# Rescheduling of the Perceiver block: longer unrolled cross-attention head, later Q projections, moved first gate/up splits, earlier first-expert down-weight splits and an earlier down-projection start

A Trainium2 kernel in raw Bass, reviewed for correctness before it was run.

## The reference

~~~python
import numpy as np
import jax
import jax.numpy as jnp
def _softmax(x, axis=-1):
    return jax.nn.softmax(x, axis=axis)
def _gelu(x):
    return jax.nn.gelu(x, approximate=True)
def _silu(x):
    return jax.nn.silu(x)
def _sigmoid(x):
    return jax.nn.sigmoid(x)
def _layernorm(x, axis=-1, eps=1e-05):
    m = jnp.mean(x, axis=axis, keepdims=True)
    v = jnp.var(x, axis=axis, keepdims=True)
    return (x - m) / jnp.sqrt(v + eps)
def _scatter_add(tgt, idx, src, axis=0):
    return tgt.at[idx].add(src)
def _segment_sum(src, seg, n):
    return jax.ops.segment_sum(src, seg, n)
kernel_name = 'mk_perceiver_d1_seqx_r2_4ba89f'
def setup_inputs(seed: int=0):
    np.random.seed(seed)
    _w = jnp.asarray
    def _rec_inputs():
        import jax
        import jax.numpy as jnp
        _rk = jax.random.key(seed)
        x = -0.000125 + 0.9999 * jax.random.normal(jax.random.fold_in(_rk, 1), (2, 512, 512), jnp.float32)
        _lenS = 512 - jax.random.randint(jax.random.fold_in(_rk, 7), (2,), 0, max(1, 512 // 4) + 1, jnp.int32)
        _lenS2 = 8192 - jax.random.randint(jax.random.fold_in(_rk, 8), (2,), 0, max(1, 8192 // 4) + 1, jnp.int32)
        _ctx_1024P = jax.random.normal(jax.random.fold_in(_rk, 11), (2, 16, 512), jnp.float32)
        _ctx_1024c = jax.random.dirichlet(jax.random.fold_in(_rk, 511), 0.3 * jnp.ones((16,), jnp.float32), (2, 8192))
        _ctx_1024t = jnp.einsum('bsk,bkd->bsd', _ctx_1024c, _ctx_1024P)
        _ctx_1024t = _ctx_1024t * jax.lax.rsqrt(jnp.mean(jnp.square(_ctx_1024t)) + 1e-12) * 0.953939
        ctx_1024 = -1.78809e-06 + 0.0312453 * (_ctx_1024t + 0.3 * jax.random.normal(jax.random.fold_in(_rk, 611), (2, 8192, 512), jnp.float32))
        return (x, ctx_1024)
    x, ctx_1024 = _rec_inputs()
    def _L0_xattn_setup():
        import jax, jax.numpy as jnp
        import numpy as np
        E, T, H, F = (16, 1024, 512, 2048)
        key = jax.random.key(seed)
        kx, k1, k2, k3 = jax.random.split(key, 4)
        s = 1.0 / np.sqrt(H)
        return {'x': jax.random.normal(kx, (E, T, H), dtype=jnp.float32), 'w1': jax.random.normal(k1, (E, F, H), dtype=jnp.float32) * s, 'v1': jax.random.normal(k2, (E, F, H), dtype=jnp.float32) * s, 'w2': jax.random.normal(k3, (E, F, H), dtype=jnp.float32) * s}
    _L0_xattn_all = _L0_xattn_setup()
    _L0_xattn_in = {k: v for k, v in _L0_xattn_all.items() if k in ()}
    del _L0_xattn_all
    def _L0_attn_setup():
        import jax, jax.numpy as jnp
        import numpy as np
        DIM = 512
        DIM_HEAD = 64
        HEADS = 8
        INNER = DIM_HEAD * HEADS
        SCALE = DIM_HEAD ** (-0.5)
        COS_SCALE = 1.0
        def layer_norm(x, w, b, eps=1e-05):
            mu = jnp.mean(x, axis=-1, keepdims=True)
            var = jnp.var(x, axis=-1, keepdims=True)
            return (x - mu) * jax.lax.rsqrt(var + eps) * w + b
        key = jax.random.key(seed)
        ks = jax.random.split(key, 6)
        x = jax.random.normal(ks[0], (4, 1024, DIM), dtype=jnp.float32)
        Wq = jax.random.normal(ks[1], (DIM, INNER), dtype=jnp.float32) * DIM ** (-0.5)
        Wkv = jax.random.normal(ks[2], (DIM, 2 * DIM_HEAD), dtype=jnp.float32) * DIM ** (-0.5)
        Wo = jax.random.normal(ks[3], (INNER, DIM), dtype=jnp.float32) * INNER ** (-0.5)
        norm_w = jnp.ones((DIM,), jnp.float32)
        norm_b = jnp.zeros((DIM,), jnp.float32)
        out_norm_w = jnp.ones((DIM,), jnp.float32)
        out_norm_b = jnp.zeros((DIM,), jnp.float32)
        return {'x': x, 'Wq': Wq, 'Wkv': Wkv, 'Wo': Wo, 'norm_w': norm_w, 'norm_b': norm_b, 'out_norm_w': out_norm_w, 'out_norm_b': out_norm_b}
    _L0_attn_all = _L0_attn_setup()
    _L0_attn_in = {k: v for k, v in _L0_attn_all.items() if k in ('Wq', 'Wkv', 'Wo', 'norm_w', 'norm_b', 'out_norm_w', 'out_norm_b')}
    del _L0_attn_all
    def _L0_ffn_setup():
        import jax, jax.numpy as jnp
        import numpy as np
        JITTER_EPS = 0.01
        NEG_INF = -jnp.inf
        def sparsemixer_eval(scores, jitter_eps):
            m1 = jnp.max(scores, axis=-1, keepdims=True)
            ind1 = jnp.argmax(scores, axis=-1)
            factor1 = jnp.maximum(jnp.abs(scores), m1)
            mask1 = jax.lax.stop_gradient((m1 - scores) / factor1 > 2.0 * jitter_eps)
            gates1 = jax.nn.softmax(jnp.where(mask1, NEG_INF, scores), axis=-1)
            mult1 = jnp.take_along_axis(gates1, ind1[:, None], axis=-1)[:, 0]
            E = scores.shape[-1]
            onehot1 = ind1[:, None] == jnp.arange(E)[None, :]
            masked_scores = jnp.where(onehot1, NEG_INF, scores)
            m2 = jnp.max(masked_scores, axis=-1, keepdims=True)
            ind2 = jnp.argmax(masked_scores, axis=-1)
            factor2 = jnp.maximum(jnp.abs(scores), m2)
            mask2 = jax.lax.stop_gradient((m2 - scores) / factor2 > 2.0 * jitter_eps)
            gates2 = jax.nn.softmax(jnp.where(mask2, NEG_INF, masked_scores), axis=-1)
            mult2 = jnp.take_along_axis(gates2, ind2[:, None], axis=-1)[:, 0]
            multiplier = jnp.stack([mult1, mult2], axis=-1)
            selected = jnp.stack([ind1, ind2], axis=-1)
            return (multiplier, selected)
        key = jax.random.key(seed)
        k0, k1, k2, k3, k4 = jax.random.split(key, 5)
        B, S, H, F, E = (2, 512, 512, 1024, 8)
        scale = 0.02
        return {'hidden_states': jax.random.normal(k0, (B, S, H), dtype=jnp.float32), 'router_w': jax.random.normal(k1, (E, H), dtype=jnp.float32) * scale, 'w_gate': jax.random.normal(k2, (E, F, H), dtype=jnp.float32) * scale, 'w_up': jax.random.normal(k3, (E, F, H), dtype=jnp.float32) * scale, 'w_down': jax.random.normal(k4, (E, H, F), dtype=jnp.float32) * scale}
    _L0_ffn_all = _L0_ffn_setup()
    _L0_ffn_in = {k: v for k, v in _L0_ffn_all.items() if k in ('router_w', 'w_gate', 'w_up', 'w_down')}
    del _L0_ffn_all
    return {'x': x, 'ctx_1024': ctx_1024, 'L0_attn_Wq': _L0_attn_in['Wq'], 'L0_attn_Wkv': _L0_attn_in['Wkv'], 'L0_attn_Wo': _L0_attn_in['Wo'], 'L0_attn_norm_w': _L0_attn_in['norm_w'], 'L0_attn_norm_b': _L0_attn_in['norm_b'], 'L0_attn_out_norm_w': _L0_attn_in['out_norm_w'], 'L0_attn_out_norm_b': _L0_attn_in['out_norm_b'], 'L0_ffn_router_w': _L0_ffn_in['router_w'], 'L0_ffn_w_gate': _L0_ffn_in['w_gate'], 'L0_ffn_w_up': _L0_ffn_in['w_up'], 'L0_ffn_w_down': _L0_ffn_in['w_down']}
def reference(x, ctx_1024, L0_attn_Wq, L0_attn_Wkv, L0_attn_Wo, L0_attn_norm_w, L0_attn_norm_b, L0_attn_out_norm_w, L0_attn_out_norm_b, L0_ffn_router_w, L0_ffn_w_gate, L0_ffn_w_up, L0_ffn_w_down):
    import jax
    import jax.numpy as jnp
    def _L0_xattn_ref(x, w1, v1, w2):
        import jax, jax.numpy as jnp
        import numpy as np
        E, T, H, F = (16, 1024, 512, 2048)
        x1 = jnp.einsum('eth,efh->etf', x, w1)
        x2 = jnp.einsum('eth,efh->etf', x, v1)
        h = jax.nn.gelu(x1, approximate=True) * x2
        return jnp.einsum('etf,efh->eth', h, w2)
    def _L0_attn_ref(x, Wq, Wkv, Wo, norm_w, norm_b, out_norm_w, out_norm_b):
        import jax, jax.numpy as jnp
        import numpy as np
        DIM = 512
        DIM_HEAD = 64
        HEADS = 8
        INNER = DIM_HEAD * HEADS
        SCALE = DIM_HEAD ** (-0.5)
        COS_SCALE = 1.0
        def layer_norm(x, w, b, eps=1e-05):
            mu = jnp.mean(x, axis=-1, keepdims=True)
            var = jnp.var(x, axis=-1, keepdims=True)
            return (x - mu) * jax.lax.rsqrt(var + eps) * w + b
        b, n, _ = x.shape
        xn = layer_norm(x, norm_w, norm_b)
        q = xn @ Wq
        kv = xn @ Wkv
        k, v = (kv[..., :DIM_HEAD], kv[..., DIM_HEAD:])
        q = q.reshape(b, n, HEADS, DIM_HEAD).transpose(0, 2, 1, 3) * SCALE
        sim = jnp.einsum('bhid,bjd->bhij', q, k) * COS_SCALE
        attn = jax.nn.softmax(sim.astype(jnp.float32), axis=-1).astype(sim.dtype)
        out = jnp.einsum('bhij,bjd->bhid', attn, v)
        out = out.transpose(0, 2, 1, 3).reshape(b, n, INNER)
        out = out @ Wo
        return layer_norm(out, out_norm_w, out_norm_b)
    def _L0_ffn_ref(hidden_states, router_w, w_gate, w_up, w_down):
        import jax, jax.numpy as jnp
        import numpy as np
        JITTER_EPS = 0.01
        NEG_INF = -jnp.inf
        def sparsemixer_eval(scores, jitter_eps):
            m1 = jnp.max(scores, axis=-1, keepdims=True)
            ind1 = jnp.argmax(scores, axis=-1)
            factor1 = jnp.maximum(jnp.abs(scores), m1)
            mask1 = jax.lax.stop_gradient((m1 - scores) / factor1 > 2.0 * jitter_eps)
            gates1 = jax.nn.softmax(jnp.where(mask1, NEG_INF, scores), axis=-1)
            mult1 = jnp.take_along_axis(gates1, ind1[:, None], axis=-1)[:, 0]
            E = scores.shape[-1]
            onehot1 = ind1[:, None] == jnp.arange(E)[None, :]
            masked_scores = jnp.where(onehot1, NEG_INF, scores)
            m2 = jnp.max(masked_scores, axis=-1, keepdims=True)
            ind2 = jnp.argmax(masked_scores, axis=-1)
            factor2 = jnp.maximum(jnp.abs(scores), m2)
            mask2 = jax.lax.stop_gradient((m2 - scores) / factor2 > 2.0 * jitter_eps)
            gates2 = jax.nn.softmax(jnp.where(mask2, NEG_INF, masked_scores), axis=-1)
            mult2 = jnp.take_along_axis(gates2, ind2[:, None], axis=-1)[:, 0]
            multiplier = jnp.stack([mult1, mult2], axis=-1)
            selected = jnp.stack([ind1, ind2], axis=-1)
            return (multiplier, selected)
        B, S, H = hidden_states.shape
        E = router_w.shape[0]
        x = hidden_states.reshape(-1, H)
        T = x.shape[0]
        logits = x @ router_w.T
        routing_weights, selected = sparsemixer_eval(logits, JITTER_EPS)
        tok = jnp.arange(T)
        dense_w = jnp.zeros((T, E), dtype=x.dtype)
        dense_w = dense_w.at[tok, selected[:, 0]].add(routing_weights[:, 0])
        dense_w = dense_w.at[tok, selected[:, 1]].add(routing_weights[:, 1])
        out = jnp.zeros_like(x)
        for e in range(E):
            h = jax.nn.silu(x @ w_gate[e].T) * (x @ w_up[e].T)
            out = out + dense_w[:, e:e + 1] * (h @ w_down[e].T)
        return out.reshape(B, S, H)
    x = x + _L0_xattn_ref(_layernorm(x, axis=-1), ctx_1024, ctx_1024, ctx_1024)
    x = x + _L0_attn_ref(_layernorm(x, axis=-1), L0_attn_Wq, L0_attn_Wkv, L0_attn_Wo, L0_attn_norm_w, L0_attn_norm_b, L0_attn_out_norm_w, L0_attn_out_norm_b)
    x = x + _L0_ffn_ref(_layernorm(x, axis=-1), L0_ffn_router_w, L0_ffn_w_gate, L0_ffn_w_up, L0_ffn_w_down)
    return x
_drawn_inputs = setup_inputs
def setup_inputs(seed=0):
    import zlib
    import numpy as np
    out = dict(_drawn_inputs(seed))
    spreads = {'L0_attn_norm_w': (1.0, 0.6),
     'L0_attn_norm_b': (0.0, 0.8),
     'L0_attn_out_norm_w': (1.0, 0.6),
     'L0_attn_out_norm_b': (0.0, 0.8)}
    factors = {'L0_attn_Wq': 8.0,
     'L0_ffn_router_w': 8.0,
     'L0_ffn_w_gate': 8.0,
     'L0_ffn_w_up': 8.0,
     'L0_ffn_w_down': 8.0}
    for name, (base, spread) in spreads.items():
        noise = np.random.default_rng([zlib.crc32(name.encode()), seed]).standard_normal(out[name].shape)
        drawn = base * np.exp(spread * noise) if base else spread * noise
        out[name] = jnp.asarray(drawn.astype(out[name].dtype))
    for name, factor in factors.items():
        out[name] = (out[name] * factor).astype(out[name].dtype)
    return out
~~~

## The kernel before

This version passed the check below.

Parts that the change does not touch are left out, as marked.

~~~python
from contextlib import ExitStack
import concourse.bass as bass
from concourse import mybir
F32 = mybir.dt.float32
F32R = mybir.dt.float32r
ALU = mybir.AluOpType
ACT = mybir.ActivationFunctionType
AX_X = mybir.AxisListType.X
P = 128
EPS = 1e-5
JITTER = 2.0 * 0.01
LOWEST = -3.0e38
def build(nc, x, ctxN_in, ctxT_in, Wq, Wkv, Wo, norm_w, norm_b, out_norm_w, out_norm_b, routerT, gate_upT, downT, out):
    B, S, D = x.shape
    L = ctxN_in.shape[1]
    E, NF = gate_upT.shape[:2]
    DH = Wkv.shape[1] // 2
    HEADS = Wq.shape[1] // DH
    SCALE = float(DH) ** -0.5
    KD = D // P
    NT = B * S // P
    TB = NT // B
    NC = L // P
    T = B * S
    PAIRS = HEADS // 2
    UNITS = HEADS * TB
    assert B == 2 and D == 512 and S == 512 and DH == 64 and KD == TB and NC % 4 == 0 and NF == 8
    SLOTS = 5
    HEAD_STEPS = 8
    x_dram = x.rearrange("b (t p) d -> p (b t) d", p=P)
    out_dram = out.rearrange("b (t p) d -> p (b t) d", p=P)
    ctxN_pairs = ctxN_in.rearrange("b (j u p) d -> (b j) p u d", u=2, p=P)
    with ExitStack() as top:
        def sem(name):
            return top.enter_context(nc.semaphore(name))
        def sb(scope, name, shape, dt=F32):
            return scope.enter_context(nc.sbuf_tensor(name, shape, dt))
        def split_sb(scope, name, shape):
            return sb(scope, name + "_hi", shape, F32R), sb(scope, name + "_lo", shape, F32R)
        bank = [top.enter_context(nc.psum_tensor(f"bank{i}", [P, 512], F32)) for i in range(8)]
        TURN = bank[0:2]
        X1, ACC = bank[2:4], bank[4:8]
        SIM, HEAD_OUT = bank[2:4] + bank[6:7], bank[4:6]
        K_BANK, V_BANK = (bank[0], bank[7]), (bank[1], bank[6])
        Q_BANK = ((bank[2], bank[4], bank[5], bank[7]), (bank[7], bank[4], bank[5], bank[7]))
        NORM_BANKS = ((bank[7], bank[5], bank[7], bank[6]), (bank[7], bank[6], bank[7], bank[6]))
        Y_OF = (bank[2:4] + bank[0:2], bank[0:2] + bank[6:8])
        GATE, UP, DOWN_OUT = bank[2:4], bank[4:6], bank[6:8]
        x_res = sb(top, "x_res", [P, NT, D])
        xT_hi, xT_lo = split_sb(top, "xT", [P, KD, T])
        xn = sb(top, "xn", [P, TB, D])
        ident = sb(top, "ident", [P, P])
        rank = sb(top, "rank", [P, E])
        neg_half = sb(top, "neg_half", [P, TB])
        rw_raw = sb(top, "rw_raw", [P, KD, E])
        rw = sb(top, "rw", [P, KD, 2, E], F32R)
        NORMS = ("a", "b", "b2", "c", "y")
        stats = {n: sb(top, f"stats_{n}", [P, NT, 6]) for n in NORMS}
# ... lines 59 to 77 left out
        hid = sb(top, "hid", [P, 2, S])
        wo_raw = sb(top, "wo_raw", [P, KD, D])
        y_sb = wo_raw
        down_raw = wo_raw
        w1 = ExitStack()
        wkv_raw = sb(w1, "wkv_raw", [P, KD, 2 * DH])
        wq_hi, wq_lo = split_sb(w1, "wq", [P, KD, D])
        wkv_hi, wkv_lo = split_sb(w1, "wkv", [P, KD, 2 * DH])
        w1.close()
        gu_raw = sb(top, "gu_raw", [P, 2, 2, KD, P])
        guT_hi, guT_lo = split_sb(top, "guT", [P, 2, 2, KD, P])
        ab = ExitStack()
        w_raw = sb(ab, "w_raw", [P, KD, D])
        nw_row = sb(ab, "nw_row", [P, D])
        nb_row = sb(ab, "nb_row", [P, D])
        ow_row = sb(ab, "ow_row", [P, D])
        ob_row = sb(ab, "ob_row", [P, D])
        wo_hi, wo_lo = split_sb(ab, "wo", [P, KD, D])
        a_ = ExitStack()
        ctxT_raw = sb(a_, "ctxT_raw", [P, 2, KD, 2 * P])
        ctxN_raw = sb(a_, "ctxN_raw", [P, 2, 2, D])
        ctxT_hi, ctxT_lo = split_sb(a_, "ctxT", [P, 2, KD, P])
        ctxN_hi, ctxN_lo = split_sb(a_, "ctxN", [P, 2, D])
        hidT_hi, hidT_lo = split_sb(a_, "hidT", [P, 2, S])
        a_.close()
        b_ = ExitStack()
        probT_hi, probT_lo = split_sb(b_, "probT", [P, 2, KD, S])
        prob = sb(b_, "prob", [P, SLOTS, S])
        q_o = sb(b_, "q_o", [P, PAIRS, 2, S], F32R)
        kT_hi, kT_lo = split_sb(b_, "kT", [P, S])
        vT = activated[:, 0, :]
        vp_hi, vp_lo = split_sb(b_, "vp", [P, TB, 3, DH])
        neg_max = sb(b_, "neg_max", [P, B * UNITS])
        row_sum = sb(b_, "row_sum", [P, B * UNITS])
        row_inv = sb(b_, "row_inv", [P, B * UNITS])
        b_.close()
        ab.close()
        c_ = ExitStack()
        dnT_hi, dnT_lo = split_sb(c_, "dnT", [P, NF, D])
        hT_hi, hT_lo = split_sb(c_, "hT", [P, NF, T])
        c_.close()
        const_ready = sem("const_ready")
# ... lines 120 to 154 left out
        gate_done, up_done, silu_done, act_done = sem("gate_done"), sem("up_done"), sem("silu_done"), sem("act_done")
        hT_hi_done, hT_lo_done = sem("hT_hi_done"), sem("hT_lo_done")
        down_done, weight_picked, combined = sem("down_done"), sem("weight_picked"), sem("combined")
        stored = sem("stored")
        def f32(ap):
            return ap.bitcast(F32)
        def quarters(b):
            return b[:, :].rearrange("p (c q) -> p c q", c=4)
        def tile_cols(t):
            return slice(t * P, (t + 1) * P)
        USES = 1 + PAIRS
        LOS = 2 + 2 * PAIRS
        def split_to(p):
            return 2 + 2 * (p + 1)
        TURN_LAG, SPLIT_LAG = 5, 4
        OUT_LAG = SPLIT_LAG + TB + 2
        PIPE = UNITS + OUT_LAG
        def pair_out(u):
            w = u - OUT_LAG + 1
            return w // (2 * TB) if w >= 0 and w % (2 * TB) == 2 * TB - 1 else None
        ADD_AT, B_STAT_AT, B_FIRST_AT, B2_STAT_AT, B2_SHIFT_AT, B_BIAS_AT = 0, 3, 9, 10, 17, 21
        Y_STAT_AT, Y_SHIFT_AT, Y_ADD_AT, C_STAT_AT, C_NORM_AT = 3, 10, 15, 16, 26
        X_BIAS_AT = 22
        TURN_AT = (26, 30)
        Q_AT = {1: 2, 2: 7, 3: 15}
        KV_AT = 36
        def tile_at(u, first, every):
            t = (u - first) // every
            return t if u >= first and (u - first) % every == 0 and t < TB else None
        ADD_ORDER = (2, 0, 1, 3)
        def q_at(u):
            return [p for p in Q_AT if Q_AT[p] == u]
        def group(n, g):
            if n == "a":
                return (range(0, TB // 2), range(TB // 2, TB), range(TB, NT))[g]
            return range(TB * g, TB * g + TB)
        def hidden_order(e_first):
            return [(c, s) for s in range(2) for c in range(NF)] if e_first else [(c, s) for c in range(NF) for s in range(2)]
        NORM_TURN, LOGITS_AT, ROUTE_AT = NF - 1, NF, NF + 1
        CTX_TURN = ({5: (TB, TB + 1), 6: (TB + 2, TB + 3)}, {6: (0, 1), 7: (2, 3)})
        def landed_at(g):
            return 16 * (g // 4 + 1)
        block = top.enter_context(nc.Block())
        @block.sync
        def _(sp):
            def load_ctx(j, s):
                sp.dma_start(ctxT_raw[:, s], ctxT_in[bass.ds(j, 1)].rearrange("a p c f -> p (a c) f")).then_inc(ctxT_loaded[s], 16)
                sp.dma_start(ctxN_raw[:, s], ctxN_pairs[bass.ds(j, 1)].rearrange("a p u d -> p (a u) d")).then_inc(ctxN_loaded[s], 16)
            for t in range(TB):
                sp.dma_start(x_res[:, t, :], x_dram[:, t, :]).then_inc(x_loaded[t], 16)
            load_ctx(0, 0)
            sp.dma_start(x_res[:, TB:NT, :], x_dram[:, TB:NT, :]).then_inc(x_rest_loaded, 16)
            load_ctx(1, 1)
            sp.dma_start(w_raw[:], Wq.rearrange("(c p) n -> p c n", p=P)).then_inc(w_loaded, 16)
            sp.dma_start(wo_raw[:], Wo.rearrange("(c p) n -> p c n", p=P)).then_inc(w_loaded, 16)
            sp.dma_start(wkv_raw[:], Wkv.rearrange("(c p) n -> p c n", p=P)).then_inc(w_loaded, 16)
            for row, w in ((nw_row, norm_w), (nb_row, norm_b), (ow_row, out_norm_w), (ob_row, out_norm_b)):
                sp.dma_start(row[:], w.rearrange("(a d) -> a d", a=1).broadcast_to([P, D])).then_inc(small_loaded, 16)
            sp.dma_start(rw_raw[:], routerT.rearrange("(c p) e -> p c e", p=P)).then_inc(small_loaded, 16)
            with sp.Fori(1, B * NC // 4) as i:
# ... lines 215 to 224 left out
            def load_down(e, k, first=False):
                if not first:
                    sp.wait_ge(dnT_lo_done, NF * e + 2 * k - 2)
                sp.dma_start(down_raw[:, 2 * (k % 2):2 * (k % 2) + 2, :],
                             downT_pairs[bass.ds(NF // 2 * e + k, 1)].rearrange("a p c d -> p (a c) d")).then_inc(down_loaded[k % 2], 16)
            sp.wait_ge(proj_done, USES * B)
            for m in range(NF):
                load_gate_up(m, m, m % 2, first=m < 2)
            sp.wait_ge(self_added, NT)
            for m in range(NF, 2 * NF):
                k = m - NF
                load_gate_up(k, m, m % 2)
                if k % 2 == 0:
                    load_down(0, k // 2, first=k < 4)
            with sp.Fori(1, E) as e:
                for c in range(NF):
                    load_gate_up(NF * e + c, NF * e + (NF + c), c % 2)
                    if c % 2 == 0:
                        load_down(e, c // 2)
# ... lines 244 to 248 left out
        def _(pool):
# ... lines 250 to 265 left out
            def weight_lo(k):
                pool.wait_ge(w_hi_done, k + 1)
                raw, hi, lo = ((w_raw, wq_hi, wq_lo), (wo_raw, wo_hi, wo_lo))[k // KD]
                c = k % KD
                nc.gpsimd.tensor_tensor(lo[:, c, :], raw[:, c, :], f32(hi[:, c, :]), ALU.subtract).then_inc(w_lo_done, 1)
                if k == 2 * KD - 1:
                    pool.wait_ge(w_hi_done, 2 * KD + 1)
                    nc.gpsimd.tensor_tensor(wkv_lo[:], wkv_raw[:], f32(wkv_hi[:]), ALU.subtract).then_inc(w_lo_done, 1)
            power("a", 0)
# ... lines 275 to 309 left out
            for b in range(B):
                for u in range(UNITS):
                    v = UNITS * b + u
                    pool.wait_ge(inv_done, v + 1)
                    p = prob[:, v % SLOTS, :]
# ... lines 315 to 328 left out
        def _(act):
# ... lines 330 to 350 left out
            def weight_hi(k):
                if k == 0:
                    act.wait_ge(w_loaded, 48)
                raw, hi = ((w_raw, wq_hi), (wo_raw, wo_hi))[k // KD]
                c = k % KD
                nc.scalar.activation(hi[:, c, :], raw[:, c, :], ACT.Copy).then_inc(w_hi_done, 1)
                if k == 2 * KD - 1:
                    nc.scalar.activation(wkv_hi[:], wkv_raw[:], ACT.Copy).then_inc(w_hi_done, 1)
            def cross_step(g, k, landed, ahead2=True, ahead1=True, first=False):
                if ahead2:
                    ctxT_hi_step(g + 2, k + 2, landed)
                if ahead1:
                    gelu_step(g + 1, k + 1, first)
                    hid_hi_step(g + 1, k + 1, first)
            for k in range(2):
                ctxT_hi_step(k, k, landed_at(k), first=True)
            gelu_step(0, 0, first=True)
            hid_hi_step(0, 0, first=True)
            for b in range(B):
                g0 = b * NC
                for k in range(HEAD_STEPS):
                    for t in CTX_TURN[b].get(k, ()):
                        xT_hi_tile("ab"[b], t, TURN)
                    cross_step(g0 + k, k, landed_at(g0 + k + 2), first=(b == 0 and k == 0))
                    if b == 1:
                        weight_hi(k)
                with act.Fori(HEAD_STEPS // 4, NC // 4 - 1) as i:
                    for k in range(4):
                        cross_step(4 * i + (g0 + k), k, 16 * i + landed_at(g0 + k + 2))
                for k in range(NC - 4, NC):
                    last = b == B - 1
                    cross_step(g0 + k, k, landed_at(g0 + k + 2), ahead2=not last or k < NC - 2, ahead1=not last or k < NC - 1)
            def guT_hi_step(m, slot, landed, free=None):
                act.wait_ge(gu_loaded[slot], landed)
                if free is not None:
                    act.wait_ge(up_done, free)
                nc.scalar.activation(guT_hi[:, slot], gu_raw[:, slot], ACT.Copy).then_inc(guT_hi_done, 1)
            def k_hi(b):
                act.wait_ge(proj_done, USES * b + 1)
                ps = K_BANK[b]
                nc.scalar.activation(vT[DH:P, :], ps[DH:P, :], ACT.Copy).then_inc(vT_done, 1)
                for half in (slice(0, DH), slice(DH, P)):
                    nc.scalar.activation(kT_hi[half, :], ps[0:DH, :], ACT.Copy).then_inc(proj_hi_done, 1)
            def v_hi(b):
                act.wait_ge(v_turned, b + 1)
# ... lines 396 to 399 left out
            def q_hi(b, p, halves=(0, 1)):
                act.wait_ge(proj_done, USES * b + 2 + p)
                if b == 1:
                    if p < PAIRS - 1:
                        act.wait_ge(y_begun, 1)
                    else:
                        act.wait_ge(y_done, TB)
                for r in halves:
# ... lines 408 to 423 left out
            for b in range(B):
# ... lines 425 to 427 left out
                for u in range(PIPE):
                    v = UNITS * b + u
                    if 0 <= u - SPLIT_LAG < UNITS:
                        w, i, h = v - SPLIT_LAG, (u - SPLIT_LAG) % TB, (u - SPLIT_LAG) // TB
                        act.wait_ge(prob_turned, w + 1)
                        if HEADS * b + h >= 2:
                            act.wait_ge(pv_done, HEADS * b + h - 1)
                        nc.scalar.activation(probT_hi[:, h % 2, :, tile_cols(i)], quarters(TURN[w % 2]),
                                             ACT.Copy).then_inc(probT_hi_done, 1)
                    if u < UNITS:
                        act.wait_ge(max_done, v + 1)
                        if v >= SLOTS:
                            act.wait_ge(prob_turned, v - SLOTS + 1)
                        nc.scalar.activation(prob[:, v % SLOTS, :], SIM[u % 3][:, :], ACT.Exp,
                                             bias=neg_max[:, v:v + 1], accum_out=row_sum[:, v:v + 1]).then_inc(exp_done, 1)
                    t = tile_at(u, (B2_SHIFT_AT, Y_SHIFT_AT)[b] + 1, 1)
                    if t is not None and b == 0:
                        normalised("b2", TB + t, xn[:, t, :], b_scaled)
                    elif t is not None:
                        normalised("y", t, y_sb[:, t, :], y_scaled)
                    for r in range(2):
                        for p in q_at(u - r):
                            q_hi(b, p, (r,))
                    t = tile_at(u, TURN_AT[b], 2)
                    if t is not None:
                        xT_hi_tile("bc"[b], (TB, 0)[b] + t, NORM_BANKS[b])
                    p = pair_out(u)
                    if p is not None:
                        act.wait_ge(pv_done, HEADS * b + 2 * p + 2)
                        nc.scalar.activation(q_o[:, p, 0, :], HEAD_OUT[p % 2][:, :], ACT.Copy).then_inc(oT_hi_done, 1)
                    if b == 0 and u == KV_AT:
                        k_hi(1)
                    if b == 0 and u == PIPE - 1:
                        v_hi(1)
                    if b == 1 and u == UNITS:
                        nc.scalar.activation(rw[:, :, 0, :], rw_raw[:], ACT.Copy).then_inc(rw_hi_done, 1)
                        for m in range(2):
                            guT_hi_step(m, m, 16)
            def dnT_hi_step(e, c, landed, first):
                act.wait_ge(down_loaded[(c // 2) % 2], landed)
                if not first:
                    act.wait_ge(down_done, NT * e)
                nc.scalar.activation(dnT_hi[:, c, :], down_raw[:, c % 4, :], ACT.Copy).then_inc(dnT_hi_done, 1)
            def silu_step(n, v, first):
                act.wait_ge(gate_done, v + 1)
                if not first:
                    act.wait_ge(act_done, v - 1)
                nc.scalar.activation(activated[:, n % 2, :], GATE[n % 2][:, :], ACT.Silu).then_inc(silu_done, 1)
            def hT_hi_step(c, s, n, v):
                act.wait_ge(act_done, v + 1)
                nc.scalar.activation(hT_hi[:, c, s * S:(s + 1) * S], hid[:, n % 2, :], ACT.Copy).then_inc(hT_hi_done, 1)
            def expert(e, first, last):
                for n, (c, s) in enumerate(hidden_order(first)):
                    v = 2 * NF * e + n
                    k = n - NF if first else n // 2
                    if first and n == NORM_TURN:
                        for t in range(TB, NT):
                            xT_hi_tile("c", t, Y_OF[1])
                    if first:
                        guT_hi_step(n + 2, n % 2, 16 * (n // 2 + 2), n + 1)
                    if k >= 0 and (first or n % 2 == 0):
                        dnT_hi_step(e, k, 32 * e + 16 * (k // 4 + 1), first)
                    silu_step(n, v, first and n < 2)
                    hT_hi_step(c, s, n, v)
                    if not first and n % 2 == 1 and not (last and k + 2 >= NF):
                        guT_hi_step(NF * e + NF + k + 2, k % 2, 64 * e + 16 * (NF // 2 + k // 2 + 2), v + 1)
                    if first and n == ROUTE_AT + 3:
                        act.wait_ge(route_gap, 1)
                        nc.scalar.activation(r_exp[:], r_gap[:], ACT.Exp, scale=-1.0).then_inc(route_exp, 1)
            y_copy(1)
            expert(0, True, False)
            with act.Fori(1, E - 1) as e:
                expert(e, False, False)
            expert(E - 1, False, True)
        @block.vector
        def _(dve):
            V = nc.vector
            def stat_tile(n, src, t):
                V.bn_stats(stats[n][:, t, :], src).then_inc(norm_stat[n], 1)
            def stat_end(n, g):
                tiles = group(n, g)
                dve.wait_ge(norm_stat[n], tiles.start + tiles.stop)
                for t in tiles:
                    V.bn_aggr(mv[n][:, t, :], stats[n][:, t, :]).then_inc(norm_stat[n], 1)
                dve.wait_ge(norm_stat[n], 2 * tiles.stop)
                tiles = slice(tiles.start, tiles.stop)
                V.tensor_scalar_add(var_eps[n][:, tiles], mv[n][:, tiles, 1], EPS).then_inc(norm_var[n], 1)
            def shift_tiles(n, g):
                dve.wait_ge(norm_rstd[n], g + 1)
                tiles = slice(group(n, g).start, group(n, g).stop)
# ... lines 518 to 615 left out
            for b in range(B):
                g0 = b * NC
                if b == 1:
                    dve.wait_ge(cross_done, NC)
                    for t in range(TB):
                        xt = x_res[:, t, :]
                        V.tensor_tensor(xt, ACC[t][:, :], xt, ALU.add).then_inc(cross_added, 1)
                for k in range(HEAD_STEPS):
                    for t in CTX_TURN[b].get(k, ()):
                        xT_lo_tile("ab"[b], t, TURN)
                    cross_step(g0 + k, k, landed_at(g0 + k + 1), first=(b == 0 and k == 0))
                    (a_norm_part, b_norm_part)[b](k)
                with dve.Fori(HEAD_STEPS // 4, NC // 4 - 1) as i:
                    for k in range(4):
                        cross_step(4 * i + (g0 + k), k, 16 * i + landed_at(g0 + k + 1))
                for k in range(NC - 4, NC):
                    last = b == B - 1
                    cross_step(g0 + k, k, landed_at(g0 + k + 1), ahead2=not last or k < NC - 2, ahead1=not last or k < NC - 1)
            def guT_lo_step(m, slot):
                dve.wait_ge(guT_hi_done, m + 1)
                V.tensor_tensor(guT_lo[:, slot], gu_raw[:, slot], f32(guT_hi[:, slot]), ALU.subtract).then_inc(guT_lo_done, 1)
# ... lines 637 to 709 left out
            for b in range(B):
                if b == 1:
                    q_lo(1, 0)
                for u in range(PIPE):
                    v = UNITS * b + u
                    if u < UNITS:
                        dve.wait_ge(sim_done, v + 1)
                        V.tensor_reduce(neg_max[:, v:v + 1], SIM[u % 3][:, :], AX_X, ALU.max, negate=True).then_inc(max_done, 1)
                    if 0 <= u - 1 < UNITS:
                        dve.wait_ge(exp_done, v)
                        V.reciprocal(row_inv[:, v - 1:v], row_sum[:, v - 1:v]).then_inc(inv_done, 1)
                    if 0 <= u - SPLIT_LAG < UNITS:
                        w, i, h = v - SPLIT_LAG, (u - SPLIT_LAG) % TB, (u - SPLIT_LAG) // TB
                        dve.wait_ge(probT_hi_done, w + 1)
                        V.tensor_tensor(probT_lo[:, h % 2, :, tile_cols(i)], quarters(TURN[w % 2]),
                                        f32(probT_hi[:, h % 2, :, tile_cols(i)]), ALU.subtract).then_inc(probT_lo_done, 1)
                    (b_behind, c_behind)[b](u)
                    for r in range(2):
                        for p in q_at(u - 1 - r):
                            q_lo(b, p, (r,))
                    t = tile_at(u, TURN_AT[b] + 1, 2)
                    if t is not None:
                        xT_lo_tile("bc"[b], (TB, 0)[b] + t, NORM_BANKS[b])
                    p = pair_out(u - 1)
                    if p is not None:
                        dve.wait_ge(oT_hi_done, PAIRS * b + p + 1)
                        V.tensor_tensor(q_o[:, p, 1, :], HEAD_OUT[p % 2][:, :], f32(q_o[:, p, 0, :]),
                                        ALU.subtract).then_inc(oT_lo_done, 1)
                    if b == 0 and u == KV_AT:
                        k_lo(1)
                    if b == 1 and u == UNITS:
                        dve.wait_ge(rw_hi_done, 1)
                        V.tensor_tensor(rw[:, :, 1, :], rw_raw[:], f32(rw[:, :, 0, :]), ALU.subtract).then_inc(rw_lo_done, 1)
                        for m in range(2):
                            guT_lo_step(m, m)
                if b == 0:
                    v_lo(1)
            def over_experts(ap):
                return ap.unsqueeze(2).broadcast_to([P, NT, E])
            def route_parts():
                step = [0]
                def then(ins):
                    step[0] += 1
                    ins.then_inc(route_step, 1)
                    dve.wait_ge(route_step, step[0])
                first, second = 0, 1
                magnitude, limit, cand, others, rest = r_tmp
                ranks = rank[:].unsqueeze(1).broadcast_to([P, NT, E])
                dve.wait_ge(logits_turned, 1)
                then(V.tensor_copy(logit2[:], TURN[0][:, 0:NT * 2 * E].rearrange("p (t e) -> p t e", e=2 * E)))
                then(V.tensor_tensor(logit[:], logit2[:, :, 0:E], logit2[:, :, E:], ALU.add))
                then(V.scalar_tensor_tensor(magnitude[:], logit[:], -1.0, logit[:], ALU.mult, ALU.max))
                for n, score in ((first, logit), (second, rest)):
                    top_b = over_experts(r_top[:, n, :])
                    then(V.tensor_reduce(r_top[:, n, :], score[:], AX_X, ALU.max))
# ... lines 765 to 789 left out
            def hidden_step(c, s, n, v, first):
                dve.wait_ge(silu_done, v + 1)
                dve.wait_ge(up_done, v + 1)
                if not first:
                    dve.wait_ge(hT_lo_done, v - 1)
                V.tensor_tensor(hid[:, n % 2, :], UP[n % 2][:, :], activated[:, n % 2, :], ALU.mult).then_inc(act_done, 1)
                dve.wait_ge(hT_hi_done, v + 1)
                V.tensor_tensor(hT_lo[:, c, s * S:(s + 1) * S], hid[:, n % 2, :],
                                f32(hT_hi[:, c, s * S:(s + 1) * S]), ALU.subtract).then_inc(hT_lo_done, 1)
            def last_norm_part(n):
                tiles = range(TB, NT)
# ... lines 801 to 809 left out
                elif n == 2:
                    dve.wait_ge(norm_rstd["y"], 2)
                    for t in tiles:
                        dve.wait_ge(y_scaled, t + 1)
                        dve.wait_ge(x_biased, t + 1)
                        V.scalar_tensor_tensor(x_res[:, t, :], y_sb[:, t % TB, :], rstd["y"][:, t:t + 1], x_res[:, t, :],
                                               ALU.mult, ALU.add).then_inc(self_added, 1)
                elif n == 3:
                    for t in tiles:
                        dve.wait_ge(self_added, t + 1)
                        stat_tile("c", x_res[:, t, :], t)
                    stat_end("c", 1)
                elif n == 4:
                    dve.wait_ge(norm_rstd["c"], 2)
                    dve.wait_ge(xn_turned["c"], TB)
                    for t in tiles:
                        norm_tile("c", t, xn_ready["c"])
            def expert(e, first, last):
                for n, (c, s) in enumerate(hidden_order(first)):
                    v = 2 * NF * e + n
                    k = n - NF if first else n // 2
                    if first and n == NORM_TURN:
                        for t in range(TB, NT):
                            xT_lo_tile("c", t, Y_OF[1])
                    if first and n == LOGITS_AT:
                        for half in range(2):
                            dve.wait_ge(logits_done, half + 1)
                            V.tensor_copy(logitT[:, half * S:(half + 1) * S], TURN[half][0:2 * E, :]).then_inc(logits_copied, 1)
                    if first:
                        guT_lo_step(n + 2, n % 2)
                    if k >= 0 and (first or n % 2 == 0):
                        dve.wait_ge(dnT_hi_done, NF * e + k + 1)
                        V.tensor_tensor(dnT_lo[:, k, :], down_raw[:, k % 4, :], f32(dnT_hi[:, k, :]),
                                        ALU.subtract).then_inc(dnT_lo_done, 1)
                    hidden_step(c, s, n, v, first and n < 2)
                    if first:
                        last_norm_part(n)
                        if ROUTE_AT <= n < ROUTE_AT + 5:
                            next(route)
                    elif n % 2 == 1 and not (last and k + 2 >= NF):
                        guT_lo_step(NF * e + (NF + k + 2), k % 2)
                if not first:
                    dve.wait_ge(combined, NT * e)
                V.tensor_copy(expert_w[:].unsqueeze(2), dense_w[:, :, bass.ds(e, 1)]).then_inc(weight_picked, 1)
                dve.wait_ge(weight_picked, e + 1)
                for t in range(NT):
                    dve.wait_ge(down_done, NT * e + (t + 1))
                    xt = x_res[:, t, :]
                    V.scalar_tensor_tensor(xt, DOWN_OUT[t % 2][:, :], expert_w[:, t:t + 1], xt,
                                           ALU.mult, ALU.add).then_inc(combined, 1)
            expert(0, True, False)
            with dve.Fori(1, E - 1) as e:
                expert(e, False, False)
            expert(E - 1, False, True)
        @block.tensor
        def _(pe):
            def product(out_ap, pairs, start=True, stop=True):
                n = len(pairs)
                for i, ((l_hi, l_lo), (r_hi, r_lo)) in enumerate(pairs):
                    nc.tensor.matmul(out_ap, l_lo, r_hi, start=start and i == 0, stop=False)
                    nc.tensor.matmul(out_ap, l_hi, r_lo, start=False, stop=False)
                    last = nc.tensor.matmul(out_ap, l_hi, r_hi, start=False, stop=stop and i == n - 1)
                return last
            def turn(dst, src):
                for i in range(4):
                    last = nc.tensor.transpose(dst[:, tile_cols(i)], src[:, tile_cols(i)], ident[:])
                return last
            def xn_turn(n, t, banks):
                pe.wait_ge(xn_ready[n], t + 1)
                if t >= len(banks):
                    pe.wait_ge(xT_lo_done[n], t - len(banks) + 1)
# ... lines 881 to 887 left out
            def x1_step(b, g, k, first=False):
# ... lines 889 to 891 left out
                product(X1[k % 2][:, :],
                        [((ctxT_hi[:, k % 2, c, :], ctxT_lo[:, k % 2, c, :]), xT_cols(c, b * S, S))
                         for c in range(KD)]).then_inc(x1_done, 1)
            def cross_out(g, k, start, stop):
                pe.wait_ge(hidT_lo_done, g + 1)
# ... lines 897 to 902 left out
            def k_and_v(b):
                pe.wait_ge(xT_lo_done["b"], TB * (b + 1))
                product(K_BANK[b][:, :], [((wkv_hi[:, c, :], wkv_lo[:, c, :]), xT_cols(c, b * S, S))
                                              for c in range(KD)]).then_inc(proj_done, 1)
            def v_turn(b):
                pe.wait_ge(vT_done, b + 1)
# ... lines 909 to 911 left out
            def q_pair(b, p):
# ... lines 913 to 920 left out
                product(Q_BANK[b][p][:, :], [((wq_hi[:, c, tile_cols(p)], wq_lo[:, c, tile_cols(p)]), xT_cols(c, b * S, S))
                                                  for c in range(KD)]).then_inc(proj_done, 1)
            def cross_step(b, g, k, ahead1=True, start=False, stop=False, first=False):
                if ahead1:
# ... lines 925 to 929 left out
            for b in range(B):
                g0 = b * NC
                for k in range(HEAD_STEPS):
                    for t in CTX_TURN[b].get(k, ()):
                        xn_turn("ab"[b], t, TURN)
                    cross_step(b, g0 + k, k, start=(k == 0), first=(b == 0 and k == 0))
                with pe.Fori(HEAD_STEPS // 4, NC // 4 - 1) as i:
                    for k in range(4):
                        cross_step(b, 4 * i + (g0 + k), k)
                for k in range(NC - 4, NC - 1):
                    cross_step(b, g0 + k, k)
                if b == 0:
                    pe.wait_ge(xT_lo_done["a"], NT)
                    cross_step(1, g0 + NC - 1, NC - 1, stop=True)
                else:
                    pe.wait_ge(w_lo_done, 2 * KD + 1)
                    k_and_v(0)
                    q_pair(0, 0)
# ... lines 948 to 964 left out
            for b in range(B):
                for u in range(PIPE):
                    v = UNITS * b + u
                    if u < UNITS:
                        h, i = u // TB, u % TB
                        if u % (2 * TB) == 0:
# ... lines 971 to 981 left out
                    if u >= OUT_LAG:
                        h, j = (u - OUT_LAG) // TB, (u - OUT_LAG) % TB
                        if j == 0:
                            pe.wait_ge(probT_lo_done, TB * (HEADS * b + h + 1))
                            n = PAIRS * b + h // 2
                            if h % 2 == 0 and n >= 2:
                                pe.wait_ge(oT_lo_done, n - 1)
                        pad = slice(1, 3) if h % 2 == 0 else slice(0, 2)
                        last = product(HEAD_OUT[(h // 2) % 2][:, :],
                                       [((vp_hi[:, j, pad].rearrange("p a d -> p (a d)"),
# ... lines 992 to 994 left out
                        if j == TB - 1:
                            last.then_inc(pv_done, 1)
                    if 0 <= u - TURN_LAG < UNITS:
                        w = v - TURN_LAG
                        pe.wait_ge(prob_done, w + 1)
# ... lines 1000 to 1003 left out
                    if t is not None:
# ... lines 1005 to 1008 left out
                        if NORM_BANKS[b][t] is SIM[2]:
                            pe.wait_ge(exp_done, UNITS * b + UNITS - 2)
                        if t >= 2:
                            pe.wait_ge(xT_lo_done["bc"[b]], (TB, 0)[b] + t - 1)
# ... lines 1013 to 1019 left out
                if b == 0:
                    q_pair(1, 0)
                else:
                    pe.wait_ge(xT_lo_done["c"], TB)
                y_begin(b)
                y_end(b)
            def hidden(e, n, slot, s, first):
                v = 2 * NF * e + n
                if not (first and n < 2):
                    pe.wait_ge(act_done, v - 1)
                for kind, bank_of, done in ((0, GATE, gate_done), (1, UP, up_done)):
                    product(bank_of[n % 2][:, :],
                            [((guT_hi[:, slot, kind, j, :], guT_lo[:, slot, kind, j, :]), xT_cols(j, s * S, S))
                             for j in range(KD)]).then_inc(done, 1)
            def expert(e, first, last):
                for n, (c, s) in enumerate(hidden_order(first)):
                    if first:
# ... lines 1037 to 1040 left out
                        if n == LOGITS_AT:
                            pe.wait_ge(xT_lo_done["c"], NT)
                            pe.wait_ge(rw_lo_done, 1)
                            for half in range(2):
                                for j in range(KD):
                                    both = rw[:, j].rearrange("p r e -> p (r e)")
                                    x_hi, x_lo = xT_cols(j, half * S, S)
                                    nc.tensor.matmul(TURN[half][0:2 * E, :], both, x_lo, start=(j == 0), stop=False)
                                    last = nc.tensor.matmul(TURN[half][0:2 * E, :], both, x_hi, start=False, stop=(j == KD - 1))
                                last.then_inc(logits_done, 1)
                        if n == LOGITS_AT + 1:
                            pe.wait_ge(logits_copied, 2)
                            for t in range(NT):
                                last = nc.tensor.transpose(TURN[0][:, 2 * E * t:2 * E * (t + 1)], logitT[:, tile_cols(t)],
                                                           ident[0:2 * E, 0:2 * E])
                            last.then_inc(logits_turned, 1)
                        pe.wait_ge(guT_lo_done, n + 1)
                    elif n % 2 == 0:
                        pe.wait_ge(guT_lo_done, NF * e + (NF + c + 1))
                    slot = n % 2 if first else c % 2
                    hidden(e, n, slot, s, first)
                for t in range(NT):
                    if t == 0:
                        pe.wait_ge(dnT_lo_done, NF * e + NF)
                        pe.wait_ge(hT_lo_done, 2 * (NF * e + NF) - 1)
                    if t == TB:
                        pe.wait_ge(hT_lo_done, 2 * (NF * e + NF))
                    if not (first and t < 2):
                        pe.wait_ge(combined, NT * e + (t - 1))
                    product(DOWN_OUT[t % 2][:, :],
                            [((hT_hi[:, c, tile_cols(t)], hT_lo[:, c, tile_cols(t)]), (dnT_hi[:, c, :], dnT_lo[:, c, :]))
                             for c in range(NF)]).then_inc(down_done, 1)
            expert(0, True, False)
            with pe.Fori(1, E - 1) as e:
                expert(e, False, False)
            expert(E - 1, False, True)
def kernel(**inputs):
    import numpy as _np
    import concourse.bacc as _bacc
    from concourse import mybir as _mybir
    from concourse.bass_utils import run_bass_kernel_spmd as _run
    given = {k.replace("L0_attn_", "").replace("L0_ffn_", ""): v for k, v in inputs.items()}
    ctx = given["ctx_1024"]
    b, length, d = ctx.shape
    e, f, _ = given["w_gate"].shape
# ... lines 1086 to 1099 left out
    for name, a in laid.items():
        a = _np.ascontiguousarray(a)
        arrays[f"in_{name}"] = a
        args.append(nc.dram_tensor(f"in_{name}", a.shape, _mybir.dt.from_np(a.dtype), kind="ExternalInput").ap())
    out = nc.dram_tensor("out_x", given["x"].shape, F32, kind="ExternalOutput").ap()
# ... lines 1105 to 1108 left out
~~~

## The change

The change rebalances engine work at the phase boundaries without altering the arithmetic. Twelve cross-attention steps per batch are unrolled instead of eight, so that the normalised tiles of the second pass are transposed later. Two Q projections move further into the attention pipeline, and the first two gate/up weight splits move past the end of it. Expert 0 splits its down weights one hidden step earlier, and its first four output tiles wait only for the half of the hidden activations that they read.

~~~diff
--- before.py
+++ after.py
@@ -25,9 +25,9 @@
     PAIRS = HEADS // 2
     UNITS = HEADS * TB
     assert B == 2 and D == 512 and S == 512 and DH == 64 and KD == TB and NC % 4 == 0 and NF == 8
     SLOTS = 5
-    HEAD_STEPS = 8
+    HEAD_STEPS = 12
     x_dram = x.rearrange("b (t p) d -> p (b t) d", p=P)
     out_dram = out.rearrange("b (t p) d -> p (b t) d", p=P)
     ctxN_pairs = ctxN_in.rearrange("b (j u p) d -> (b j) p u d", u=2, p=P)
     with ExitStack() as top:
@@ -175,9 +175,9 @@
         ADD_AT, B_STAT_AT, B_FIRST_AT, B2_STAT_AT, B2_SHIFT_AT, B_BIAS_AT = 0, 3, 9, 10, 17, 21
         Y_STAT_AT, Y_SHIFT_AT, Y_ADD_AT, C_STAT_AT, C_NORM_AT = 3, 10, 15, 16, 26
         X_BIAS_AT = 22
         TURN_AT = (26, 30)
-        Q_AT = {1: 2, 2: 7, 3: 15}
+        Q_AT = {1: 2, 2: 12, 3: 18}
         KV_AT = 36
         def tile_at(u, first, every):
             t = (u - first) // every
             return t if u >= first and (u - first) % every == 0 and t < TB else None
@@ -190,9 +190,9 @@
             return range(TB * g, TB * g + TB)
         def hidden_order(e_first):
             return [(c, s) for s in range(2) for c in range(NF)] if e_first else [(c, s) for c in range(NF) for s in range(2)]
         NORM_TURN, LOGITS_AT, ROUTE_AT = NF - 1, NF, NF + 1
-        CTX_TURN = ({5: (TB, TB + 1), 6: (TB + 2, TB + 3)}, {6: (0, 1), 7: (2, 3)})
+        CTX_TURN = ({5: (TB, TB + 1), 6: (TB + 2, TB + 3)}, {8: (0, 1), 9: (2, 3)})
         def landed_at(g):
             return 16 * (g // 4 + 1)
         block = top.enter_context(nc.Block())
         @block.sync
@@ -371,9 +371,9 @@
                 for k in range(HEAD_STEPS):
                     for t in CTX_TURN[b].get(k, ()):
                         xT_hi_tile("ab"[b], t, TURN)
                     cross_step(g0 + k, k, landed_at(g0 + k + 2), first=(b == 0 and k == 0))
-                    if b == 1:
+                    if b == 1 and k < 2 * KD:
                         weight_hi(k)
                 with act.Fori(HEAD_STEPS // 4, NC // 4 - 1) as i:
                     for k in range(4):
                         cross_step(4 * i + (g0 + k), k, 16 * i + landed_at(g0 + k + 2))
@@ -458,12 +458,10 @@
                     if b == 0 and u == KV_AT:
                         k_hi(1)
                     if b == 0 and u == PIPE - 1:
                         v_hi(1)
-                    if b == 1 and u == UNITS:
+                    if b == 1 and u == UNITS + TB:
                         nc.scalar.activation(rw[:, :, 0, :], rw_raw[:], ACT.Copy).then_inc(rw_hi_done, 1)
-                        for m in range(2):
-                            guT_hi_step(m, m, 16)
             def dnT_hi_step(e, c, landed, first):
                 act.wait_ge(down_loaded[(c // 2) % 2], landed)
                 if not first:
                     act.wait_ge(down_done, NT * e)
@@ -478,23 +476,25 @@
                 nc.scalar.activation(hT_hi[:, c, s * S:(s + 1) * S], hid[:, n % 2, :], ACT.Copy).then_inc(hT_hi_done, 1)
             def expert(e, first, last):
                 for n, (c, s) in enumerate(hidden_order(first)):
                     v = 2 * NF * e + n
-                    k = n - NF if first else n // 2
+                    k = n - NF + 1 if first else n // 2
                     if first and n == NORM_TURN:
                         for t in range(TB, NT):
                             xT_hi_tile("c", t, Y_OF[1])
                     if first:
                         guT_hi_step(n + 2, n % 2, 16 * (n // 2 + 2), n + 1)
-                    if k >= 0 and (first or n % 2 == 0):
+                    if 0 <= k < NF and (first or n % 2 == 0):
                         dnT_hi_step(e, k, 32 * e + 16 * (k // 4 + 1), first)
                     silu_step(n, v, first and n < 2)
                     hT_hi_step(c, s, n, v)
                     if not first and n % 2 == 1 and not (last and k + 2 >= NF):
                         guT_hi_step(NF * e + NF + k + 2, k % 2, 64 * e + 16 * (NF // 2 + k // 2 + 2), v + 1)
                     if first and n == ROUTE_AT + 3:
                         act.wait_ge(route_gap, 1)
                         nc.scalar.activation(r_exp[:], r_gap[:], ACT.Exp, scale=-1.0).then_inc(route_exp, 1)
+            for m in range(2):
+                guT_hi_step(m, m, 16)
             y_copy(1)
             expert(0, True, False)
             with act.Fori(1, E - 1) as e:
                 expert(e, False, False)
@@ -736,13 +736,11 @@
                         V.tensor_tensor(q_o[:, p, 1, :], HEAD_OUT[p % 2][:, :], f32(q_o[:, p, 0, :]),
                                         ALU.subtract).then_inc(oT_lo_done, 1)
                     if b == 0 and u == KV_AT:
                         k_lo(1)
-                    if b == 1 and u == UNITS:
+                    if b == 1 and u == UNITS + TB:
                         dve.wait_ge(rw_hi_done, 1)
                         V.tensor_tensor(rw[:, :, 1, :], rw_raw[:], f32(rw[:, :, 0, :]), ALU.subtract).then_inc(rw_lo_done, 1)
-                        for m in range(2):
-                            guT_lo_step(m, m)
                 if b == 0:
                     v_lo(1)
             def over_experts(ap):
                 return ap.unsqueeze(2).broadcast_to([P, NT, E])
@@ -826,9 +824,9 @@
                         norm_tile("c", t, xn_ready["c"])
             def expert(e, first, last):
                 for n, (c, s) in enumerate(hidden_order(first)):
                     v = 2 * NF * e + n
-                    k = n - NF if first else n // 2
+                    k = n - NF + 1 if first else n // 2
                     if first and n == NORM_TURN:
                         for t in range(TB, NT):
                             xT_lo_tile("c", t, Y_OF[1])
                     if first and n == LOGITS_AT:
@@ -836,9 +834,9 @@
                             dve.wait_ge(logits_done, half + 1)
                             V.tensor_copy(logitT[:, half * S:(half + 1) * S], TURN[half][0:2 * E, :]).then_inc(logits_copied, 1)
                     if first:
                         guT_lo_step(n + 2, n % 2)
-                    if k >= 0 and (first or n % 2 == 0):
+                    if 0 <= k < NF and (first or n % 2 == 0):
                         dve.wait_ge(dnT_hi_done, NF * e + k + 1)
                         V.tensor_tensor(dnT_lo[:, k, :], down_raw[:, k % 4, :], f32(dnT_hi[:, k, :]),
                                         ALU.subtract).then_inc(dnT_lo_done, 1)
                     hidden_step(c, s, n, v, first and n < 2)
@@ -856,8 +854,10 @@
                     dve.wait_ge(down_done, NT * e + (t + 1))
                     xt = x_res[:, t, :]
                     V.scalar_tensor_tensor(xt, DOWN_OUT[t % 2][:, :], expert_w[:, t:t + 1], xt,
                                            ALU.mult, ALU.add).then_inc(combined, 1)
+            for m in range(2):
+                guT_lo_step(m, m)
             expert(0, True, False)
             with dve.Fori(1, E - 1) as e:
                 expert(e, False, False)
             expert(E - 1, False, True)
@@ -1061,9 +1061,9 @@
                     hidden(e, n, slot, s, first)
                 for t in range(NT):
                     if t == 0:
                         pe.wait_ge(dnT_lo_done, NF * e + NF)
-                        pe.wait_ge(hT_lo_done, 2 * (NF * e + NF) - 1)
+                        pe.wait_ge(hT_lo_done, NF if first else 2 * (NF * e + NF) - 1)
                     if t == TB:
                         pe.wait_ge(hT_lo_done, 2 * (NF * e + NF))
                     if not (first and t < 2):
                         pe.wait_ge(combined, NT * e + (t - 1))
~~~

## The check

The check is the build for the chip, then a run in the instruction-level simulator with its race detector on. The run must end, and the outputs must be finite and agree with the reference within bounds. The ways it can end:

A. it passes
B. a data race: two accesses to the same memory (SBUF, PSUM or DRAM) that nothing orders, a PSUM bank conflict among them
C. a semaphore race: a wait that different increments can meet, or an increment or clear that is not ordered with a wait and can change what the wait sees
D. deadlock or hang: instructions wait on each other for ever, whether the build finds the cycle, the simulator stops, or the run times out
E. NaN or inf turns up in an output or on the way
F. wrong values: finite, but they differ from the reference by more than the check allows
G. a read of memory that was never written or still holds another tile's data, or an access out of bounds
H. the build refuses the kernel: no space, an operand or instruction that the hardware rules do not allow, or a check of the builder such as low-precision accumulation
I. the chip stops the program with an error

## The review, before the run

**Longer head.** NC is 64. The head covers k = 0..11, `Fori(HEAD_STEPS // 4, NC // 4 - 1)` covers i = 3..14 (g = 12..59), and the tail covers 60..63, so nothing is skipped or repeated. ACT, DVE and PE take their bounds from the same constant. SP's context loop does not depend on it. `16 * i + landed_at(g0 + k + 2)` still equals the direct formula.

`weight_hi` indexes a two-entry tuple by `k // KD`, so k = 8 would fail. The guard `k < 2 * KD` closes that, and `w_hi_done` still reaches 9. The norm helpers now also run for k = 8..11. The old transposes at 5/6 and 6/7 already needed the norms finished before step 7, so later calls should be empty. The helper bodies and Pool's calls of `weight_lo` are not shown.

`CTX_TURN` at 8/9 moves PE, ACT and DVE together, and later than the producer. TURN is banks 0 and 1, which are disjoint from X1 and ACC.

**Q projections.** OUT_LAG is 10, so HEAD_OUT[1] (bank 5) is first written at u = 18.
- Pair 2 is projected into bank 5 at u = 12. ACT reads it at 12 and 13, DVE at 13 and 14.
- PV for head 2 waits `probT_lo_done` ≥ TB·3 = 12, which DVE posts at u = 15, after both q_lo halves. Batch 1 waits for 44, again at u = 15. This is the tightest place, with one step to spare.
- Pair 2 is needed by SIM at u = 16 and pair 3 at u = 24. Their low parts finish at DVE u = 14 and 20.
- Pair 3 uses bank 7 at 18..20. The next user of bank 7 is the norm transpose near u = 26 (30 in batch 1), after PE's pair-3 operand wait at u = 24.
- `proj_done` order is unchanged. SP's wait for 10 still covers the last reads of wq before gu_raw and guT reuse that space.

**ACT/PE cycle check.** At u = 18 ACT needs PE's transpose from u = 19. That needs exp 16 and prob 14, both available earlier. PE does not wait for q_hi of pair 3 before u = 24.

**First gate/up splits.** ACT waits `gu_loaded` ≥ 16 and DVE waits `guT_hi_done`, with m = 0, 1 still before m = 2. PE waits `guT_lo_done` ≥ n+1. SP's loads m < 8 do not depend on `self_added`, so DVE reaches n = 2 and releases the rest. The rw split at u = 36 lies inside PIPE = 42 on both engines and precedes the logits.

**Down weights.** In expert 0, k = n−7 gives 0..7 at n = 7..14, and n = 15 is excluded on both engines.
- Load (0,0) needs `guT_lo_done` ≥ 7 (n = 4) and `self_added` = 8 (n = 2), in time for n = 7.
- Loads (0,2), (0,3) and (1,0) need `dnT_lo_done` ≥ 2, 4 and 6, reached at n = 8, 10 and 12. Their consumers are at n ≥ 11, n ≥ 13 and expert 1. Load m = 17, queued behind (1,0), is needed at n = 15.
- dnT overlays w_raw, the norm rows and wo. `self_added` waits `y_scaled` and `x_biased`, and SP waits `self_added`, so those reads are over.

**Reduced wait.** Expert 0 orders s outermost, so `hT_lo_done` ≥ 8 means columns 0..511 are complete for every c. Tiles 0..3 read only those columns. The s = 1 writes are disjoint, and t = 4 waits for 16. Each hT_lo follows its hT_hi. Banks 6 and 7 were last read by the "c" low splits, and PE waited `xT_lo_done["c"]` ≥ NT at the logits.

**Numerics.** Operands, accumulation order and dtypes are unchanged.

Least trusted: the unseen helpers that might depend on the old head length, then the bank 5 hand-over.

A 84%, B 5%, C 1%, D 4%, E 1%, F 1%, G 1%, H 3%, I 0%.

Forecast: A

## The result

The version passed the check.

## Which parts matter

Each of these was run through the same check:

- the change without its part at lines 29 to 179 (from `HEAD_STEPS = 8`) of the kernel before: deadlocked ("DeadlockException: Deadlock detected! / simulate(): machine quiescent with 76 timeline(s) still parked — deadlock: /   core 0 I-101: parked on SemWait { wait: SyncWait { sync_type: semaphore, id: 161, ant_name: Some("proj_done"), wait_mode: sem_ge_imm, wait_value: Some(10), wait_reg: None }, receive_overhead_ns: 0 }")
- the change without its part at lines 194 to 375 (from `CTX_TURN = ({5: (TB, TB + 1), 6: (TB + 2, TB + 3)}, {6: (0, 1), 7: (2,`) of the kernel before: was refused by the build ("IndexError: tuple index out of range /   line 1105, in kernel: build(nc, *args, out) /   line 328, in build: @block.scalar")
- the change without its part at lines 840 to 1065 (from `if k >= 0 and (first or n % 2 == 0):`) of the kernel before: was refused by the build ("IndexError: index 8 for dimension 1 is out of range [0, 8) for [128, 8, 512]. Note bass does not support negative indexing. /   line 1103, in kernel: build(nc, *args, out) /   line 502, in build: @block.vector")

## Why

The version passed, so it is safe in the simulator as a whole. The three runs with a part left out decide three points where parts of the change depend on each other. The rest below is reading.

**Loop bound and turn table (a run decides).** Batch 1's transposes now sit at keys 8 and 9 of `CTX_TURN`. In the code shown only `for k in range(HEAD_STEPS)` looks the table up, so the bound must exceed 9, and 12 does. The first partial run kept the old bound and the old `Q_AT`, and it deadlocked. The printed wait is on `proj_done` ≥ 10. The message does not name the engine; the value fits SP's `sp.wait_ge(proj_done, USES * B)` after its context loads, and also ACT's wait in `q_hi(1, 3)`, which comes only inside the attention loop.

Read in code order, PE in batch 1 reaches `k_and_v(0)`. That opens with `pe.wait_ge(xT_lo_done["b"], TB * (b + 1))`, a wait for 4. DVE's calls for tiles 0..3 of "b" belong to the batch-1 head and are never made at a bound of 8. Its next "b" calls lie in the attention loop, which needs PE. So PE waits for work that is never issued, and SP waits for PE's projections. Only one of the 76 parked waits is printed. The increment inside `xT_lo_tile` is left out.

**Step coverage.** `Fori(HEAD_STEPS // 4, NC // 4 - 1)` resumes at 12 // 4 = 3, that is g = 12. A bound of 10 would resume at 8 and repeat two steps (not run).

**Weight splits in the longer head (a run decides).** `weight_hi` indexes a two-entry tuple with `k // KD`, and k = 8 gives 2. `if b == 1 and k < 2 * KD:` stops at 7. The run without this part, which also kept the old `CTX_TURN`, was refused with "tuple index out of range" under `@block.scalar`.

**Down weights one step earlier (a run decides the bound).** `k = n - NF + 1` gives 0 at n = 7 and 8 at n = 15, so `0 <= k < NF` is needed on ACT and DVE. The run with DVE's old guard was refused with "index 8 for dimension 1 is out of range [0, 8)". That part also covers the added DVE `guT_lo_step` calls and the PE wait, so it does not isolate them.

The earlier start does not close a cycle. SP's loads follow `sp.wait_ge(self_added, NT)`, which DVE completes at n = 2. Asking for k = 0 at n = 2 would hang: ACT would wait for the load before its silu of n = 2, and DVE needs that silu before it posts `self_added` (not run).

**Bank 5.** By `Q_AT`, pair 2 is projected there at u = 12 (PE's call is left out), and DVE's low halves run at u = 13 and 14. HEAD_OUT[1] is first written at u = 18, after `pe.wait_ge(probT_lo_done, TB * (HEADS * b + h + 1))`. For head 2 of batch 0 that is 12, posted at DVE's u = 15. By this line alone 12 is the last good value: at 13 the second half would run in u = 15 after that post. The body under `if u % (2 * TB) == 0:` at u = 16 may add a wait, but it is left out. An unordered overlap would be serious. The Trainium skill's "PSUM — Partial Sum Buffer" says two engines on one bank and quadrant at once raise a collision error. Not run.

**Reduced PE wait.** In expert 0 `hidden_order` puts s outermost, so eight `hT_lo` increments cover every c for columns 0..511. Tiles 0..3 read only those, and t = 4 waits for 16. Other experts put c outermost, where eight would cover only four c, so `if first` carries the correctness. Not run separately.

**First gate/up splits.** ACT and DVE both move them after the attention loop. ACT waits only for `gu_loaded`, and SP issues those loads after `proj_done` = 10, so nothing shown waits back. Not run separately.

Not settled: the norm helpers and the load waits, whose lines are left out, and which of the unisolated parts has slack.

## On a chip

The pass does not show that the dense completion increments are harmless on silicon. The Trainium skill's "VectorE: DVE Perf Modes" names a trn2 bug in which high-rate semaphore increments from one engine can deadlock another, and this code puts an increment on nearly every ACT and DVE instruction shown. Nothing shown says whether the simulator models that, or whether the new schedule is faster.

## The review in hindsight

The forecast was right. It rested on closing each suspicion with counts: the `k < 2 * KD` guard, "n = 15 is excluded on both engines", the bank 5 steps, and the s-outermost order behind the reduced wait. The partial runs confirmed that the first is needed, and the second for DVE's guard; ACT's guard was not run alone.

One dependency went unstated. The review said "`CTX_TURN` at 8/9 moves PE, ACT and DVE together", but did not say that the keys must lie below the loop bound, though its "The head covers k = 0..11" implies that they do. That bound is what makes the move legal, and the run with 8 deadlocked. Comparing the keys with `for k in range(HEAD_STEPS)` would have made it explicit.

"Load (0,0) needs `guT_lo_done` ≥ 7" was given as fact although the body of `load_gate_up` is left out.

## What to carry to other kernels

When a change moves entries of a table keyed by a loop index, compare every key with the bound of the loop that looks it up: an unreached key silently drops work, and the waits on that work can hang. When a loop grows, or an index is shifted earlier by one, work out the index on the last trip for every body inside it. Check each engine's copy of the guard, since one stale copy was enough for the build to refuse the kernel.
